# A change to a kernel

A Trainium2 kernel in raw Bass. Each change is traced through the code before it is run; then its result is given, and at the end why.

## The inputs

From the reference program:

~~~python
kernel_name = 'mk_seq_postln_d2_jaxref_r8_070d94'
~~~

The reference program's inputs, by name, type and shape:

~~~text
L0_attn_x: float32 [1, 2048, 128]
L0_attn_Wq: float32 [128, 1024]
L0_attn_Wk: float32 [128, 1024]
L0_attn_Wv: float32 [128, 1024]
L0_attn_Wo: float32 [1024, 128]
L0_attn_bo: float32 [128]
L0_ffn_W1: float32 [512, 128]
L0_ffn_b1: float32 [512]
L0_ffn_W2: float32 [128, 512]
L0_ffn_b2: float32 [128]
L1_attn_qkv_w: float32 [192, 128]
L1_attn_qkv_alpha: float32 [192, 1]
L1_attn_bias_q: float32 [1, 16, 1, 1]
L1_attn_bias_k: float32 [1, 16, 1, 1]
L1_attn_q_alpha: float32 [1, 16, 1, 1]
L1_attn_q_zp: float32 [1, 16, 1, 1]
L1_attn_k_alpha: float32 [1, 16, 1, 1]
L1_attn_k_zp: float32 [1, 16, 1, 1]
L1_attn_v_alpha: float32 [1, 16, 1, 1]
L1_attn_v_zp: float32 [1, 16, 1, 1]
L1_attn_attn_alpha: float32 [1, 16, 1, 1]
L1_attn_attn_zp: float32 [1, 16, 1, 1]
L1_attn_proj_w: float32 [128, 64]
L1_attn_proj_b: float32 [128]
L1_attn_proj_alpha: float32 [128, 1]
L1_ffn_Wg: float32 [128, 16]
L1_ffn_bg: float32 [16]
L1_ffn_W1: float32 [16, 128, 512]
L1_ffn_b1: float32 [16, 512]
L1_ffn_W2: float32 [16, 512, 128]
L1_ffn_b2: float32 [16, 128]
~~~

## The kernel

This version passes the check below. Parts that the changes do not touch are left out, as marked.

~~~python
from contextlib import ExitStack
import numpy as np
import concourse.bass as bass
from concourse import mybir
F32 = mybir.dt.float32
F16 = mybir.dt.float16
BF16 = mybir.dt.bfloat16
I32 = mybir.dt.int32
U32 = mybir.dt.uint32
ALU = mybir.AluOpType
ACT = mybir.ActivationFunctionType
AX = mybir.AxisListType.X
P = 128
S = 2048
D = 128
TILES = S // P
HEADS = 16
HD = 64
PAIRS = HEADS // 2
GROUPS = TILES // 4
RAW_MASK = -8e9
EXP_SCALE = 1.0 / 8.0
VW = 2 * HD + 1
VSTRIDE = VW + 1
ACC = 256
RING = 4
LEAD = 2
class Unit:
    def __init__(self, group, pair):
        self.group = group
        first = 2 * pair
        self.first = pair == 0
        self.last = pair == 2 * group + 1
        r = [max(0, j - 4 * group) for j in (first, first + 1)]
        second = 512 if r[0] == 0 else (4 - r[0]) * P
        self.keys = [(first, r[0], 0), (first + 1, r[1], second)]
        self.width = second + (4 - r[1]) * P
UNITS = [Unit(g, p) for g in range(GROUPS) for p in range(2 * g + 2)]
NU = len(UNITS)
BODY = 2 * NU
def max_jobs(group):
    return [("max", group, r, c) for c in range(group + 1) for r in range(4)]
def job_plan():
    plan = [[] for _ in range(NU)]
    def put(step, ahead, jobs):
        plan[step] += [(ahead, j) for j in jobs]
    m0, m1, m2, m3 = max_jobs(0), max_jobs(1), max_jobs(2), max_jobs(3)
    put(0, 1, [("kq", 0)])
    put(0, 0, m3[0:1])
    put(1, 0, m3[1:3] + [("shift", 2)])
    put(2, 1, [("kq", 1)])
    put(2, 0, m3[3:5])
    put(3, 0, m3[5:7])
    put(4, 1, [("kq", 2)])
    put(4, 0, m3[7:9])
    put(5, 0, m3[9:11])
    put(6, 1, [("kq", 3)])
    put(6, 0, m3[11:13])
    put(7, 0, m3[13:16])
    put(9, 0, [("shift", 3)])
    put(9, 1, [("v", 0)])
    put(10, 1, [("v", 1)] + m0[0:2])
    put(11, 1, m0[2:4] + m1[0:1])
    put(12, 1, m1[1:4])
    put(13, 1, [("shift", 0)] + m1[4:6])
    put(14, 1, m1[6:8] + m2[0:1])
    put(15, 1, m2[1:3])
    put(16, 1, [("shift", 1)] + m2[3:5])
    put(17, 1, m2[5:7])
    put(18, 1, m2[7:10])
# ... lines 71 to 77 stand in the diff
class Job:
    def __init__(self, index, trip, head, what):
        self.bank = index % 2
        self.before = index // 2 + (0 if trip is None else trip * (JOBS_PER_TRIP // 2))
        self.head = head
        self.side = head % 2
        self.kind = what[0]
        self.what = what
        self.trip = trip
    def heads_done(self):
        return self.head if self.trip is None else self.trip * 2 + self.head
    def shifts_done(self, group):
        return self.heads_done() * GROUPS + group
def jobs_of(trip, step):
    if step is None:
        return [Job(i, None, 0, w) for i, w in enumerate(FIRST_JOBS)]
    at = len(FIRST_JOBS)
    for s in range(step):
        at += len(PLAN[s % NU])
    return [Job(at + i, trip, step // NU + ahead, w) for i, (ahead, w) in enumerate(PLAN[step % NU])]
def shift_job(trip, head, group):
    if trip is None:
        return [j for j in jobs_of(None, None) if j.what == ("shift", group)][0], 0
    if group < 2 and head == 0:
        steps, head, back = range(NU, BODY), 2, JOBS_PER_TRIP // 2
    else:
        steps, back = range(BODY), 0
    for s in steps:
        for j in jobs_of(trip, s):
            if j.what == ("shift", group) and j.head == head:
                return j, back
class Memory:
    def __init__(self, nc, kept, ctx):
        def keep(name, shape, dt=F32):
            return kept.enter_context(nc.sbuf_tensor(name, shape, dt))
        def sb(name, shape, dt=F32):
            return ctx.enter_context(nc.sbuf_tensor(name, shape, dt))
        self.psum = kept.enter_context(nc.psum_tensor("psum", [P, 8, 512], F32))
        self.x = keep("x", [P, TILES, D])
        self.heads_out = keep("heads_out", [P, TILES, HEADS * HD])
        self.ident = keep("ident", [P, P])
        self.ident16 = keep("ident16", [P, P], F16)
        self.wo = keep("wo", [P, PAIRS, D])
        self.ffn_w1 = keep("ffn_w1", [P, 4, D])
        self.ffn_w2 = keep("ffn_w2", [P, 4 * D])
        self.ffn_b1 = keep("ffn_b1", [P, 4])
        self.xt_hi = sb("xt_hi", [P, S], F16)
        self.xt_lo = sb("xt_lo", [P, S], F16)
        self.wkq_hi = sb("wkq_hi", [P, HEADS + 1, 2 * HD], F16)
        self.wkq_lo = sb("wkq_lo", [P, HEADS + 1, 2 * HD], F16)
        self.wv_hi = sb("wv_hi", [P, (HEADS + 1) * HD], F16)
        self.wv_lo = sb("wv_lo", [P, (HEADS + 1) * HD], F16)
        self.identb = sb("identb", [P, P], BF16)
        self.mask_ik = sb("mask_ik", [P, P], BF16)
# ... lines 132 to 137 stand in the diff
        self.q_hm = [sb(f"q_hm{i}", [HD + 1, S], F16) for i in range(2)]
        self.v = [sb(f"v{i}", [P, TILES, VSTRIDE], F16) for i in range(2)]
        self.part_max = sb("part_max", [P, 2, 4, 4])
        self.neg_max = sb("neg_max", [P, 2, 4], F16)
        self.prob = [sb(f"prob{i}", [P, 1024]) for i in range(RING)]
        self.prob_hi = [sb(f"prob_hi{i}", [P, 1024], F16) for i in range(RING)]
        self.prob_lo = [sb(f"prob_lo{i}", [P, 1024], F16) for i in range(RING)]
        self.acc_copy = sb("acc_copy", [P, 2, 4, VW])
        self.acc_sum = sb("acc_sum", [P, 2, 4, HD])
        self.inv_sum = sb("inv_sum", [P, 2, 4, 1])
        self.scores = [self.psum[:, 2 * b:2 * b + 2, :].rearrange("p b n -> p (b n)") for b in range(2)]
        self.bank = [self.psum[:, 4 + b, :] for b in range(2)]
        self.acc = [self.psum[:, 6 + b, :] for b in range(2)]
def setup(nc, m, ins, early, sem):
    wraw = [m.heads_out[:, t, :] for t in range(3)]
    loaded, consts, turned, ready = sem("loaded"), sem("consts"), sem("turned"), sem("ready")
    x_loaded = sem("x_loaded")
    cast, moved = sem("cast"), sem("moved")
    with nc.Block() as block:
        @block.sync
        def _(sp):
            sp.dma_start(m.x[:], ins["L0_attn_x"].rearrange("a (t p) d -> p (a t) d", p=P)).then_inc(x_loaded, 16)
            for t, n in enumerate(("L0_attn_Wk", "L0_attn_Wq", "L0_attn_Wv")):
                sp.dma_start(wraw[t], ins[n]).then_inc(loaded, 16)
            sp.dma_start(m.wo[:], ins["L0_attn_Wo"].rearrange("(a p) n -> p a n", p=P)).then_inc(early, 16)
            sp.dma_start(m.ffn_w1[:], ins["L0_ffn_W1"].rearrange("(a p) n -> p a n", p=P)).then_inc(early, 16)
            sp.dma_start(m.ffn_w2[:], ins["L0_ffn_W2"]).then_inc(early, 16)
            with nc.allow_non_contiguous_dma("one small vector, once"):
                sp.dma_start(m.ffn_b1[:], ins["L0_ffn_b1"].rearrange("(a p) -> p a", p=P)).then_inc(early, 16)
        @block.gpsimd
        def _(pool):
            pool.memset(m.ident[:], 0.0).then_inc(consts, 1)
            pool.memset(m.mask_ik[:], 0.0).then_inc(consts, 1)
            pool.memset(m.mask_ki[:], 0.0).then_inc(consts, 1)
            pool.wait_ge(consts, 3)
            pool.affine_select(out=m.ident[:], in_=m.ident[:], compare_op=ALU.not_equal, fill=1.0,
                               base=0, pattern=[[-1, P]], channel_multiplier=1).then_inc(consts, 1)
            pool.affine_select(out=m.mask_ik[:], in_=m.mask_ik[:], compare_op=ALU.is_ge, fill=RAW_MASK,
                               base=0, pattern=[[-1, P]], channel_multiplier=1).then_inc(consts, 1)
            pool.affine_select(out=m.mask_ki[:], in_=m.mask_ki[:], compare_op=ALU.is_ge, fill=RAW_MASK,
                               base=0, pattern=[[1, P]], channel_multiplier=-1).then_inc(consts, 1)
            pool.wait_ge(consts, 4)
            pool.tensor_scalar(m.ident16[:], m.ident[:], 1.0, None, ALU.mult).then_inc(consts, 1)
            pool.tensor_scalar(m.identb[:], m.ident[:], 1.0, None, ALU.mult).then_inc(consts, 1)
            for side in range(2):
                pool.memset(m.v[side][:, :, 2 * HD:VW], 1.0).then_inc(consts, 1)
            for w in (m.wkq_hi[:, HEADS, :], m.wkq_lo[:, HEADS, :], m.wv_hi[:, HEADS * HD:], m.wv_lo[:, HEADS * HD:]):
                pool.memset(w, 0.0).then_inc(consts, 1)
        @block.tensor
        def _(pe):
            pe.wait_ge(consts, 4)
            pe.wait_ge(x_loaded, 16)
            for b in range(4):
                for t in range(4):
                    last = pe.transpose(m.psum[:, b, t * P:(t + 1) * P], m.x[:, 4 * b + t, :], m.ident[:])
                last.then_inc(turned, 1)
        def heads_of(w):
            return w.rearrange("p (h d) -> p h d", d=HD)
        @block.scalar
        def _(act):
            for b in range(4):
                act.wait_ge(turned, b + 1)
                act.activation(m.xt_hi[:, b * 512:(b + 1) * 512], m.psum[:, b, :], ACT.Copy).then_inc(cast, 1)
            act.wait_ge(loaded, 48)
            act.activation(m.wkq_hi[:, 0:HEADS, 0:HD], heads_of(wraw[0]), ACT.Copy).then_inc(cast, 1)
            act.activation(m.wkq_hi[:, 0:HEADS, HD:2 * HD], heads_of(wraw[1]), ACT.Copy).then_inc(cast, 1)
            act.activation(m.wv_hi[:, 0:HEADS * HD], wraw[2], ACT.Copy).then_inc(cast, 1)
        @block.vector
        def _(dve):
            for side in range(2):
                dve.memset(m.k_l1[side][HD:HD + 1, :], 1.0).then_inc(moved, 1)
            for b in range(4):
                dve.wait_ge(cast, b + 1)
                c = slice(b * 512, (b + 1) * 512)
                dve.tensor_tensor(m.xt_lo[:, c], m.psum[:, b, :], m.xt_hi[:, c], ALU.subtract).then_inc(ready, 1)
            dve.wait_ge(loaded, 48)
            for t in range(2):
                dve.wait_ge(cast, 5 + t)
                c = slice(t * HD, (t + 1) * HD)
                dve.tensor_tensor(m.wkq_lo[:, 0:HEADS, c], heads_of(wraw[t]), m.wkq_hi[:, 0:HEADS, c],
                                  ALU.subtract).then_inc(ready, 1)
            dve.wait_ge(cast, 7)
            dve.tensor_tensor(m.wv_lo[:, 0:HEADS * HD], wraw[2], m.wv_hi[:, 0:HEADS * HD],
                              ALU.subtract).then_inc(ready, 1)
def attention(nc, m, sem):
    bank_full = [sem("bank_full0"), sem("bank_full1")]
    bank_free = [sem("bank_free0"), sem("bank_free1")]
    high_done = sem("high_done")
    low_done = sem("low_done")
    kq_spread = sem("kq_spread")
    neg_max_ready = sem("neg_max_ready")
    scores_full = sem("scores_full")
    exp_done = sem("exp_done")
    low_dve = sem("low_dve")
    low_pool = sem("low_pool")
    prob_free = sem("prob_free")
    acc_free = sem("acc_free")
    inv_ready = sem("inv_ready")
    sum_ready = sem("sum_ready")
    norm_done = sem("norm_done")
    def share(u):
# ... lines 239 to 244 stand in the diff
            def run(job):
                full, free = bank_full[job.bank], bank_free[job.bank]
                out = m.bank[job.bank]
                if job.trip is not None or job.before > 0:
                    pe.wait_ge(free, job.before)
                if job.kind == "kq":
                    c = slice(job.what[1] * 512, (job.what[1] + 1) * 512)
                    h = job.heads_done()
                    hi = m.wkq_hi[:, bass.ds(h, 1), :].rearrange("p a n -> p (a n)")
                    lo = m.wkq_lo[:, bass.ds(h, 1), :].rearrange("p a n -> p (a n)")
                    pe.matmul(out, hi, m.xt_hi[:, c], start=True, stop=False)
                    pe.matmul(out, hi, m.xt_lo[:, c], start=False, stop=False)
                    pe.matmul(out, lo, m.xt_hi[:, c], start=False, stop=True).then_inc(full, 1)
                elif job.kind == "v":
                    h = job.heads_done()
                    hi = m.wv_hi[:, bass.ds(h * HD, HD)]
                    lo = m.wv_lo[:, bass.ds(h * HD, HD)]
                    for t in range(8):
                        tok = slice((8 * job.what[1] + t) * P, (8 * job.what[1] + t + 1) * P)
                        o = out[:, t * HD:(t + 1) * HD]
                        pe.matmul(o, m.xt_hi[:, tok], hi, start=True, stop=False)
                        pe.matmul(o, m.xt_hi[:, tok], lo, start=False, stop=False)
                        last = pe.matmul(o, m.xt_lo[:, tok], hi, start=False, stop=True)
                    last.then_inc(full, 1)
                elif job.kind == "max":
                    _, g, r, c = job.what
                    if (g, r, c) == (0, 0, 0):
                        load_wait(pe, job.heads_done() + 1)
                    tile = 4 * g + r
                    q = m.q_hl[job.side][0:HD, tile * P:(tile + 1) * P]
                    width = 512 if c < g else (r + 1) * P
                    k = m.k_hh[job.side][0:HD, c * 512:c * 512 + width]
                    last = pe.matmul(out[:, 0:width], q, k, start=True, stop=(c < g))
                    if c == g:
                        last = pe.matmul(out[:, width - P:width], m.identb[:], m.mask_ik[:],
                                         start=False, stop=True)
                    last.then_inc(full, 1)
                else:
                    g = job.what[1]
                    pe.wait_ge(neg_max_ready, job.shifts_done(g) + 1)
                    for r in range(4):
                        last = pe.matmul(out[0:1, r * P:(r + 1) * P], m.neg_max[:, g % 2, r:r + 1],
                                         m.ident16[:], start=True, stop=True)
                    last.then_inc(full, 1)
            def scores(trip, s):
                u, head = UNITS[s % NU], s // NU
                out = m.scores[s % 2]
                units = s if trip is None else trip * BODY + s
                if trip is not None or s >= 2:
                    pe.wait_ge(exp_done, units - 1)
                if u.first:
                    job, back = shift_job(trip, head, u.group)
                    pe.wait_ge(bank_free[job.bank], job.before - back + 1)
                side = head % 2
                for j, r, col in u.keys:
                    n = (4 - r) * P
                    o = out[:, col:col + n]
                    keys = slice(j * P, (j + 1) * P)
                    queries = slice((4 * u.group + r) * P, (4 * u.group + 4) * P)
                    pe.matmul(o, m.k_hh[side][:, keys], m.q_hl[side][:, queries], start=True, stop=False)
                    if j >= 4 * u.group:
                        pe.matmul(o[:, 0:P], m.identb[:], m.mask_ki[:], start=False, stop=False)
                    last = pe.matmul(o, m.k_l1[side][:, keys], m.q_hm[side][:, queries], start=False, stop=True)
                last.then_inc(scores_full, 1)
            def weigh(trip, s):
                u, side = UNITS[s % NU], s // NU
                pe.wait_ge(low_dve, trip * BODY + s + 1)
                pe.wait_ge(low_pool, trip * BODY + s + 1)
                if u.first:
                    pe.wait_ge(acc_free, trip * 2 * GROUPS + side * GROUPS + u.group + 1)
                for j, first, col in u.keys:
                    for r in range(first, 4):
                        c = slice(col + (r - first) * P, col + (r - first + 1) * P)
                        a = (r % 2) * ACC
                        o = m.acc[r // 2][:, a:a + VW]
                        pe.matmul(o, m.prob_hi[s % RING][:, c], m.v[side][:, j, 0:VW],
                                  start=(j == 0 and r % 2 == 0), stop=False, skip_group_check=True)
                        last = pe.matmul(o[:, HD:VW], m.prob_lo[s % RING][:, c], m.v[side][:, j, HD:VW],
                                         start=False, stop=(j == 4 * u.group + r), skip_group_check=True)
                last.then_inc(prob_free, 1)
            for job in jobs_of(None, None):
                run(job)
            for s in range(LEAD):
                scores(None, s)
            with pe.Fori(0, PAIRS) as trip:
                for s in range(BODY):
                    jobs = jobs_of(trip, s)
                    half = (len(jobs) + 1) // 2
                    for job in jobs[:half]:
                        run(job)
                    scores(trip, s + LEAD)
                    for job in jobs[half:]:
                        run(job)
                    weigh(trip, s)
        @block.scalar
        def _(act):
            def run(job):
                full, free = bank_full[job.bank], bank_free[job.bank]
                src = m.bank[job.bank]
# ... lines 344 to 357 stand in the diff
                                   ACT.Copy).then_inc(free, 1)
            def exp_high(trip, s):
                u = UNITS[s % NU]
                n = s if trip is None else trip * BODY + s
                act.wait_ge(scores_full, n + 1)
                act.wait_ge(prob_free, n + 1)
                act.activation(m.prob_hi[s % RING][:, 0:u.width], m.scores[s % 2][:, 0:u.width], ACT.Exp,
                               scale=EXP_SCALE)
            def exp_full(s):
                u = UNITS[s % NU]
                act.activation(m.prob[s % RING][:, 0:u.width], m.scores[s % 2][:, 0:u.width], ACT.Exp,
                               scale=EXP_SCALE).then_inc(exp_done, 1)
            def copy_acc(trip, s):
                g = UNITS[s % NU].group
                n = trip * 2 * GROUPS + (s // NU) * GROUPS + g
                act.wait_ge(prob_free, trip * BODY + s + 1 + RING)
                act.wait_ge(norm_done, n + 1)
                for b in range(2):
                    src = m.acc[b].rearrange("p (t n) -> p t n", n=ACC)[:, :, 0:VW]
                    last = act.activation(m.acc_copy[:, g % 2, 2 * b:2 * b + 2, :], src, ACT.Copy)
                last.then_inc(acc_free, 1)
            for job in jobs_of(None, None):
                run(job)
            for s in range(LEAD - 1):
                exp_high(None, s)
                exp_full(s)
            with act.Fori(0, PAIRS) as trip:
                for s in range(BODY):
                    exp_high(trip, s + LEAD - 1)
                    if s > 0 and UNITS[(s - 1) % NU].last:
                        copy_acc(trip, s - 1)
                    for job in jobs_of(trip, s):
                        run(job)
                    exp_full(s + LEAD - 1)
                copy_acc(trip, BODY - 1)
        @block.vector
        def _(dve):
# ... lines 395 to 402 stand in the diff
                    width = 512 if c < g else (r + 1) * P
                    dve.tensor_reduce(m.part_max[:, g % 2, r, c:c + 1], src[:, 0:width], AX, ALU.max).then_inc(free, 1)
                    if (r, c) == (3, g):
                        dve.wait_ge(free, job.before + 1)
# ... lines 407 to 422 stand in the diff
                c = slice(0, share(u))
                b = s % RING
                dve.tensor_tensor(m.prob_lo[b][:, c], m.prob[b][:, c], m.prob_hi[b][:, c],
                                  ALU.subtract).then_inc(low_dve, 1)
            def invert(trip, s):
                g = UNITS[s % NU].group
                n = trip * 2 * GROUPS + (s // NU) * GROUPS + g
                dve.wait_ge(acc_free, n + 2)
                dve.reciprocal(m.inv_sum[:, g % 2, :, :], m.acc_copy[:, g % 2, :, 2 * HD:VW]).then_inc(inv_ready, 1)
            for job in jobs_of(None, None):
                run(job)
            with dve.Fori(0, PAIRS) as trip:
                for s in range(BODY):
                    low(trip, s)
                    for job in jobs_of(trip, s):
                        run(job)
                    if s > 0 and UNITS[(s - 1) % NU].last:
                        invert(trip, s - 1)
                invert(trip, BODY - 1)
        @block.gpsimd
        def _(pool):
            def low(trip, s):
                u = UNITS[s % NU]
                pool.wait_ge(exp_done, trip * BODY + s + 1)
                c = slice(share(u), u.width)
                b = s % RING
                pool.tensor_tensor(m.prob_lo[b][:, c], m.prob[b][:, c], m.prob_hi[b][:, c],
                                   ALU.subtract).then_inc(low_pool, 1)
            def normalise(trip, s):
                u, side = UNITS[s % NU], s // NU
                g = u.group
                n = trip * 2 * GROUPS + side * GROUPS + g
                pool.wait_ge(inv_ready, n + 1)
                a = m.acc_copy[:, g % 2, :, :]
                pool.tensor_tensor(m.acc_sum[:, g % 2, :, :], a[:, :, 0:HD], a[:, :, HD:2 * HD],
                                   ALU.add).then_inc(sum_ready, 1)
                pool.wait_ge(sum_ready, n + 1)
# ... lines 460 to 471 stand in the diff
        @block.sync
        def _(sp):
            def spread(heads, side):
                hi, lo = m.kq_hi, m.kq_lo
                for dst, src in ((m.k_hh[side][0:HD, :], hi[0:HD, :]), (m.q_hl[side][0:HD, :], hi[HD:P, :]),
# ... lines 477 to 490 stand in the diff
FF = 512
FT = FF // P
Q1 = 64
H1 = 4
SCALE1 = H1 ** -0.5
EXPERTS = 16
CAP = S // EXPERTS
ROW = D + 1
YE = 4
SLOTS = 8
G = 512
PARAMS = ["L1_attn_bias_q", "L1_attn_bias_k", "L1_attn_q_alpha", "L1_attn_k_alpha", "L1_attn_v_alpha",
          "L1_attn_q_zp", "L1_attn_k_zp", "L1_attn_v_zp", "L1_attn_attn_alpha", "L1_attn_attn_zp"]
BQ, BK, QA, KA, VA, QZ, KZ, VZ, AA, AZ = range(10)
class Chain:
    def __init__(self, engine, sem, base=0):
        self.engine, self.sem, self.base, self.count = engine, sem, base, 0
    def mark(self, instruction):
        instruction.then_inc(self.sem, 1)
        self.count += 1
    def wait(self):
        self.engine.wait_ge(self.sem, self.base + self.count)
    def step(self, instruction):
        self.mark(instruction)
        self.wait()
def moments(dve, c, stats, mv):
    c.mark(dve.tensor_tensor(mv[:, :, 0:2], stats[:, :, 1:3], stats[:, :, 4:6], ALU.add))
    c.step(dve.tensor_tensor(mv[:, :, 2:3], stats[:, :, 1:2], stats[:, :, 4:5], ALU.subtract))
    c.step(dve.scalar_tensor_tensor(mv[:, :, 3:4], mv[:, :, 2:3], 0.25, mv[:, :, 2:3], ALU.mult, ALU.mult))
    c.mark(dve.tensor_scalar(mv[:, :, 0:1], mv[:, :, 0:1], 0.5, None, ALU.mult))
    c.step(dve.scalar_tensor_tensor(mv[:, :, 1:2], mv[:, :, 1:2], 1.0 / D, mv[:, :, 3:4], ALU.mult, ALU.add))
class Tail:
    def __init__(self, nc, m, ctx):
        def sb(name, shape, dt=F32):
            return ctx.enter_context(nc.sbuf_tensor(name, shape, dt))
        self.nc = nc
        self.ew1 = sb("ew1", [P, SLOTS, FF])
        self.ew2 = sb("ew2", [P, SLOTS, FT, D])
        self.eb2 = sb("eb2", [P, EXPERTS, D])
        self.x2 = sb("x2", [P, TILES, D])
        self.x2t = sb("x2t", [P, 2, S], F16)
        self.wkq1 = sb("wkq1", [P, 3 * Q1], F16)
        self.ext = sb("ext", [P, 2, GROUPS])
        self.ext1 = sb("ext1", [P, 2])
        self.row = sb("row", [1, 10, HEADS])
        self.aw_row = sb("aw_row", [1, 3 * Q1])
        self.bad = sb("bad", [1, 1], I32)
        self.y1 = m.x
        self.free = m.heads_out[:].rearrange("p t n -> p (t n)")
        self.ones = sb("ones", [P, P])
        self.bo_b = sb("bo_b", [P, D])
        self.b2_b = sb("b2_b", [P, D])
        self.pb_b = sb("pb_b", [P, D])
        self.bg_b = sb("bg_b", [P, EXPERTS])
        self.pw = sb("pw", [P, Q1])
        self.pa = sb("pa", [P, 1])
    def scope(self, ctx):
        self.sb = lambda name, shape, dt=F32: ctx.enter_context(self.nc.sbuf_tensor(name, shape, dt))
def load_expert(queue, t, ins, e):
    s = e % SLOTS
    queue.dma_start(t.ew1[:, s, :], ins["L1_ffn_W1"][e, :, :]).then_inc(t.w_loaded[s], 16)
    queue.dma_start(t.ew2[:, s, :, :], ins["L1_ffn_W2"][e, :, :].rearrange("(f p) n -> p f n", p=P))\
        .then_inc(t.w_loaded[s], 16)
def layer0_rest(nc, m, t, ins, early, sem):
    sb = t.sb
# ... lines 556 to 590 left out
    halves = lambda bank: bank.bitcast(F16)
# ... lines 592 to 616 left out
    def low_o(engine, g, j):
        n = g * 8 + j
        engine.wait_ge(ot_hi_done, n + 1)
        return engine.tensor_tensor(ot_lo[n % 3][:].rearrange("p a n -> p (a n)"), ot[n % 3][:],
                                    ot_hi[n % 3][:].rearrange("p a n -> p (a n)"), ALU.subtract)
    with nc.Block() as block:
        @block.sync
        def _(sp):
            with nc.allow_non_contiguous_dma("small parameters, once"):
                sp.dma_start(t.bo_b[:], ins["L0_attn_bo"].partition_broadcast(P)).then_inc(bo_loaded, 16)
                sp.dma_start(qkv[:], ins["L1_attn_qkv_w"].rearrange("(a p) n -> p a n", p=Q1)).then_inc(qkv_loaded, 16)
                sp.dma_start(qkv_a[:], ins["L1_attn_qkv_alpha"].rearrange("(a p) n -> p a n", p=Q1))\
                    .then_inc(qkv_loaded, 16)
                sp.dma_start(t.b2_b[:], ins["L0_ffn_b2"].partition_broadcast(P)).then_inc(b2_loaded, 16)
# ... lines 631 to 637 left out
                for dst, src in loads:
                    sp.dma_start(dst, src).then_inc(loaded, 16)
            for e in range(SLOTS):
                load_expert(sp, t, ins, e)
            sp.wait_ge(loaded, 16 * len(loads))
        @block.tensor
        def _(pe):
# ... lines 645 to 682 left out
            def range_product(g):
# ... lines 684 to 686 left out
                tok = slice(g * G, (g + 1) * G)
# ... lines 688 to 725 left out
            def step(g):
                ffn, norm, projection = g >= 0, g + 1 < GROUPS, g + 2 < GROUPS
                def half(j):
                    if projection:
# ... lines 730 to 766 left out
        def _(act):
            act.wait_ge(early, 16 * 4)
            act.activation(wo_hi[:], m.wo[:], ACT.Copy).then_inc(wo_hi_done, 1)
            def high_o(g, j):
                act.wait_ge(o_turned, g * 8 + j + 1)
                b = (g * 8 + j) % 3
                act.activation(ot_hi[b][:].rearrange("p a n -> p (a n)"), turned_o[b], ACT.Copy)
                act.activation(ot[b][:], turned_o[b], ACT.Copy).then_inc(ot_hi_done, 1)
# ... lines 775 to 777 left out
            def high_x(g, n):
                act.wait_ge(x_ready[n], g + 1)
                x = x1[:] if n == 0 else t.x2[:, g * 4:g * 4 + 4, :]
                act.activation(x_hi[n][:], x, ACT.Copy).then_inc(x_hi_done[n], 1)
            def place_x(g, n):
                dst = x1t[g % 2][:] if n == 0 else t.x2t[:, :, g * G:(g + 1) * G]
                act.wait_ge(x_turned[n], g + 1)
                act.activation(dst, halves(x_bank).rearrange("p (a n) -> p a n", a=2), ACT.Copy).then_inc(xt_done[n], 1)
# ... lines 786 to 792 left out
            act.activation(w1t[:], halves(up_bank[0])[:, 0:FF], ACT.Copy)
            act.activation(w2t[:].rearrange("p a n -> p (a n)"), halves(up_bank[1])[:, 0:FF], ACT.Copy)\
                .then_inc(w_placed, 1)
            def step(g):
                ffn, norm, projection = g >= 0, g + 1 < GROUPS, g + 2 < GROUPS
                def half(j):
                    if projection:
# ... lines 800 to 826 left out
                else:
                    act.wait_ge(w_turned, 2)
                    act.activation(t.wkq1[:], halves(down_bank)[:, 0:3 * Q1], ACT.Copy).then_inc(w_placed, 1)
# ... lines 830 to 832 left out
        def _(dve):
# ... lines 834 to 840 left out
            dve.tensor_tensor(wo_lo[:], m.wo[:], wo_hi[:], ALU.subtract).then_inc(wo_lo_done, 1)
# ... lines 842 to 858 left out
            def norm(g, n, x):
# ... lines 860 to 866 left out
                for k in range(4):
                    last = dve.tensor_scalar(x[:, k, :], r[n][:, k, :], mv[:, k, 0:1], rstd[:, k:k + 1],
                                             ALU.subtract, ALU.mult)
# ... lines 870 to 873 left out
                dve.tensor_tensor(x_lo[n][:], x, x_hi[n][:], ALU.subtract).then_inc(x_lo_done[n], 1)
# ... lines 875 to 905 left out
        def _(pool):
            pool.sem_inc(y_read, 1)
# ... lines 908 to 921 left out
            def low_up(g, f):
                pool.wait_ge(up_done, g * FT + f + 1)
                pool.tensor_tensor(up_lo[:, f, :], up[:, f, :], up_hi[:, f, :], ALU.subtract).then_inc(up_lo_done, 1)
            def step_of(g):
                ffn, projection = g >= 0, g + 2 < GROUPS
                def half(j):
                    if projection:
# ... lines 929 to 944 left out
def attention1_check(nc, m, t, sem):
    sb = t.sb
# ... lines 947 to 950 left out
    empty = t.free[:, 0:TILES * ROW].rearrange("p (a n) -> p a n", n=ROW)
    zero_done, filled = sem("c_zero"), sem("c_filled")
    t.rows_in = nc.dram_tensor("expert_rows", (S, ROW), F32, kind="Internal").ap()
    t.rows_out = nc.dram_tensor("expert_out", (S, D), F32, kind="Internal").ap()
    full, chain, asked, expd = (sem("c_full"), sem("c_chain"), sem("c_asked"), sem("c_exp"))
    with nc.Block() as block:
        @block.tensor
        def _(pe):
            for k in range(2):
                last = turn_rows(pe, m.psum[0:1, 4, k * P:(k + 1) * P], t.ext1[:, k:k + 1], m.ident[:])
            last.then_inc(full, 1)
        @block.vector
        def _(dve):
# ... lines 964 to 968 left out
            dve.wait_ge(full, 1)
            for k in range(2):
# ... lines 971 to 978 left out
                c.step(dve.tensor_tensor(q, q, both(prm[:, 2:4, :]), ALU.subtract))
# ... lines 980 to 982 left out
            c.step(dve.tensor_tensor(mag[:, 2, Q1:P], v[:, 0, Q1:P], v[:, 1, Q1:P], ALU.subtract))
# ... lines 984 to 1006 left out
        def _(sp):
            sp.wait_ge(zero_done, 2)
            sp.dma_start(t.rows_in.rearrange("(e c) d -> c e d", c=P), empty[:]).then_inc(filled, 16)
            sp.dma_start(t.rows_out.rearrange("(e c) d -> c e d", c=P), empty[:, :, 0:D]).then_inc(filled, 16)
            sp.wait_ge(filled, 32)
# ... lines 1012 to 1015 left out
def attention1_general(nc, m, t, sem):
    sb = t.sb
    qt = t.free[0:Q1, 0:3 * S].rearrange("p (a n) -> p a n", n=S)
# ... lines 1019 to 1030 left out
    e = t.free[:, 3 * S:4 * S]
    at = t.free[:, 4 * S:5 * S]
# ... lines 1033 to 1043 left out
    with nc.Block() as block:
# ... lines 1045 to 1056 left out
        def _(pe):
            taken = pe.value_load(t.bad[0:1, 0:1], min_val=0, max_val=1)
            with pe.If(taken):
# ... lines 1060 to 1065 left out
                for k in range(3):
                    if k:
                        pe.wait_ge(dve_done, 12 + 6 * k)
                    for c in range(4):
                        o = m.psum[0:Q1, c, :]
                        w = t.wkq1[:, k * Q1:(k + 1) * Q1]
                        tok = slice(c * G, (c + 1) * G)
# ... lines 1073 to 1115 left out
        def _(dve):
            taken = dve.value_load(t.bad[0:1, 0:1], min_val=0, max_val=1)
            with dve.If(taken):
# ... lines 1119 to 1137 left out
                for k in range(3):
# ... lines 1139 to 1146 left out
                    c.step(dve.tensor_scalar(x, x, col(12), col(6), ALU.subtract, ALU.mult))
# ... lines 1148 to 1161 left out
                with dve.Fori(0, HEADS) as h:
                    with dve.Fori(0, TILES) as i:
# ... lines 1164 to 1176 left out
                        c.step(dve.tensor_scalar(e[:], e[:], -ROUND, hp[:, 2:3], ALU.add, ALU.subtract))
# ... lines 1178 to 1192 left out
def experts(nc, m, t, ins, out, sem):
    sb = t.sb
# ... lines 1195 to 1202 left out
    x3t = t.free[:, 0:S]
# ... lines 1204 to 1211 left out
    before = sb("e_before", [P, TILES + 1, EXPERTS], BF16)
# ... lines 1213 to 1226 left out
    back = t.free[:, S:2 * S].rearrange("p (a n) -> p a n", n=D)
# ... lines 1228 to 1251 left out
    def tiles(g):
        return slice(4 * g, 4 * g + 4)
    with nc.Block() as block:
        @block.sync
        def _(sp):
            sp.dma_start(wg[:], ins["L1_ffn_Wg"]).then_inc(loaded, 16)
            sp.dma_start(b1r[:], ins["L1_ffn_b1"]).then_inc(loaded, 16)
            sp.wait_ge(scattered, 16 * TILES)
            for b in range(4):
                src = rows_in[4 * b * P:(4 * b + 4) * P, :].rearrange("(e c) d -> c e d", c=P)
                sp.dma_start(xe[:, tiles(b), :], src).then_inc(xe_loaded[b], 16)
            for e in range(EXPERTS - SLOTS):
                sp.wait_ge(down_done, e + 1)
                load_expert(sp, t, ins, e + SLOTS)
            for i in range(YE):
                sp.wait_ge(y_sent[i], 16 * (EXPERTS // YE))
            for g in range(GROUPS):
                src = rows_out[4 * g * P:(4 * g + 4) * P, :].rearrange("(t p) d -> p t d", p=P)
                sp.dma_start(back[:, tiles(g), :], src).then_inc(back_loaded[g], 16)
            for g in range(GROUPS):
                sp.wait_ge(out_ready, g + 1)
                dst = out[:, 4 * g * P:(4 * g + 4) * P, :].rearrange("a (t p) d -> p (a t) d", p=P)
                sp.dma_start(dst, r[:, tiles(g), :]).then_inc(stored, 16)
            sp.wait_ge(stored, 16 * GROUPS)
# ... lines 1276 to 1296 left out
        def _(act):
# ... lines 1298 to 1300 left out
            act.activation(b1[:].rearrange("p e f -> p f e"), m.psum[:, 6, 0:FT * EXPERTS].rearrange("p (f e) -> p f e", e=EXPERTS),
                           ACT.Copy).then_inc(b1_placed, 1)
            for g in range(GROUPS):
                act.wait_ge(x3_turned, g + 1)
                act.activation(x3t[:, g * G:(g + 1) * G], m.psum[:, g, :], ACT.Copy).then_inc(x3_placed, 1)
            act.wait_ge(lm_ready, GROUPS)
            act.activation(ex[:], lm[:], ACT.Exp).then_inc(exp_done, 1)
            for b in range(4):
                act.wait_ge(xe_turned, b + 1)
                act.activation(xet[:, b * G:(b + 1) * G], m.psum[:, b, :], ACT.Copy).then_inc(xe_placed, 1)
# ... lines 1311 to 1323 left out
        def _(pe):
# ... lines 1325 to 1340 left out
            def count(g):
                pe.wait_ge(hot_ready, g + 1)
                pe.matmul(count_bank[g % 2], tri[:], hot[:, tiles(g), :].rearrange("p a n -> p (a n)"), start=True, stop=False)
                pe.matmul(count_bank[g % 2], onesb[:], before[:, tiles(g), :].rearrange("p a n -> p (a n)"),
# ... lines 1345 to 1385 left out
        def _(dve):
# ... lines 1387 to 1391 left out
            c.step(dve.memset(before[:, 0, :], 0.0))
# ... lines 1393 to 1396 left out
            def normed(g):
                for k in range(4 * g, 4 * g + 4):
                    last = dve.tensor_scalar(x3[:, k, 0:D], r[:, k, :], mv[:, k, 0:1], rstd[:, k:k + 1],
                                             ALU.subtract, ALU.mult)
                last.then_inc(x3_ready, 1)
            def choose(g):
# ... lines 1403 to 1411 left out
                dve.tensor_tensor(lm[:, s, :], logit[:, s, :], top[:, s, 0:1].broadcast_to([P, 4, EXPERTS]),
                                  ALU.subtract).then_inc(lm_ready, 1)
# ... lines 1414 to 1417 left out
                for k in range(4 * g + 1, 4 * g + 5):
                    last = dve.tensor_tensor(before[:, k, :], before[:, k - 1, :], hot[:, k - 1, :], ALU.add)
# ... lines 1420 to 1464 left out
            def finish(g):
                dve.wait_ge(last_dev, g + 1)
                c.step(dve.reciprocal(rstd[:, tiles(g)], dev[:, tiles(g)]))
                for k in range(4 * g, 4 * g + 4):
                    last = dve.tensor_scalar(r[:, k, :], r[:, k, :], mv[:, k, 0:1], rstd[:, k:k + 1],
                                             ALU.subtract, ALU.mult)
# ... lines 1471 to 1484 left out
        def sem(name):
            return kept.enter_context(nc.semaphore(name))
# ... lines 1487 to 1498 left out
def kernel(**inputs):
# ... lines 1500 to 1503 left out
    for name in INPUTS:
        a = np.ascontiguousarray(inputs[name])
        arrays[f"in_{name}"] = a
        ins[name] = nc.dram_tensor(f"in_{name}", a.shape, mybir.dt.from_np(a.dtype), kind="ExternalInput").ap()
    out = nc.dram_tensor("out_x", (1, S, D), F32, kind="ExternalOutput").ap()
# ... lines 1509 to 1511 left out
~~~

## The check

Each version is built for the chip and then run in the instruction-level simulator with its race detector on. The run must end, and the outputs must be finite and agree with the reference within bounds. A version can fail by a data race, a semaphore race, a deadlock, NaN or inf, wrong values, a read of memory that it has not written, or a refusal by the build. The simulator fills memory that was never written with NaN and refuses most reads of bytes that still belong to an earlier tile. The race detector takes semaphore waits and drains, with what follows from them, as order. Queue order serves between TensorE's matmuls and transposes, except in the row-tile case below; on another engine it does not order a compute instruction's write after an earlier compute instruction's read, whatever the distance. It also counts as data races, when nothing orders them, two engines on one PSUM bank and 32-partition quadrant, reads included; two matmuls from different row tiles of one tiling mode into one bank and quadrant; and two Pool instructions in which different Q7 cores both read or both write the same 16 partitions, the cores being counted from each operand's start partition. A wait on an engine's compute instruction covers its earlier compute instructions. Most reads of SBUF or PSUM bytes last written under another tensor's name are refused, padding included.

## Change 1, to the kernel above

~~~diff
--- before.py
+++ after.py
@@ -71,7 +71,6 @@
     put(19, 1, m2[10:12])
     return plan
 PLAN = job_plan()
-LAST_KQ = [(1, ("kq", 3)) in step for step in PLAN].index(True)
 FIRST_JOBS = [what for step in PLAN for ahead, what in step if ahead]
 JOBS_PER_TRIP = 2 * sum(len(p) for p in PLAN)
 assert JOBS_PER_TRIP % 2 == 0
@@ -132,6 +131,7 @@
         self.mask_ki = sb("mask_ki", [P, P], BF16)
         self.kq_hi = sb("kq_hi", [P, S], F16)
         self.kq_lo = sb("kq_lo", [P, S], F16)
+        self.full = sb("full", [P, 512])
         self.k_hh = [sb(f"k_hh{i}", [P, S], F16) for i in range(2)]
         self.q_hl = [sb(f"q_hl{i}", [P, S], F16) for i in range(2)]
         self.k_l1 = [sb(f"k_l1{i}", [HD + 1, S], F16) for i in range(2)]
@@ -239,6 +239,8 @@
         return u.width * 9 // 640 * 32
     def load_wait(engine, count):
         engine.wait_ge(kq_spread, 96 * count)
+    def projection(job):
+        return job.what[1] + (4 if job.kind == "v" else 0)
     with nc.Block() as block:
         @block.tensor
         def _(pe):
@@ -344,14 +346,19 @@
                 if job.kind == "max":
                     return
                 act.wait_ge(full, job.before + 1)
+                if job.kind in ("kq", "v"):
+                    n = job.heads_done() * 6 + projection(job)
+                    if projection(job) == 0 and not (job.trip is None):
+                        load_wait(act, job.heads_done())
+                    act.wait_ge(low_done, n + 1)
                 if job.kind == "kq":
-                    c = slice(job.what[1] * 512, (job.what[1] + 1) * 512)
-                    if job.what[1] == 0 and not (job.trip is None):
-                        load_wait(act, job.heads_done())
-                    act.activation(m.kq_hi[:, c], src, ACT.Copy).then_inc(high_done, 1)
+                    act.activation(m.kq_hi[:, job.what[1] * 512:(job.what[1] + 1) * 512], src, ACT.Copy)
                 elif job.kind == "v":
-                    v = m.v[job.side][:, 8 * job.what[1]:8 * job.what[1] + 8, HD:2 * HD]
-                    act.activation(v, src.rearrange("p (t d) -> p t d", d=HD), ACT.Copy).then_inc(high_done, 1)
+                    act.activation(m.v[job.side][:, 8 * job.what[1]:8 * job.what[1] + 8, HD:2 * HD],
+                                   src.rearrange("p (t d) -> p t d", d=HD), ACT.Copy)
+                if job.kind in ("kq", "v"):
+                    act.activation(m.full[:], src, ACT.Copy).then_inc(high_done, 1)
+                    act.sem_inc(free, 1)
                 else:
                     g = job.what[1]
                     act.activation(m.q_hm[job.side][HD:HD + 1, g * 512:(g + 1) * 512], src[0:1, :],
@@ -395,8 +402,6 @@
             def run(job):
                 full, free = bank_full[job.bank], bank_free[job.bank]
                 src = m.bank[job.bank]
-                if job.kind == "shift":
-                    return
                 if job.kind == "max":
                     _, g, r, c = job.what
                     dve.wait_ge(full, job.before + 1)
@@ -407,16 +412,6 @@
                         dve.wait_ge(bank_free[1 - job.bank], job.before + job.bank)
                         dve.tensor_reduce(m.neg_max[:, g % 2, :], m.part_max[:, g % 2, :, 0:g + 1], AX, ALU.max,
                                           negate=True).then_inc(neg_max_ready, 1)
-                    return
-                k = job.what[1] + (4 if job.kind == "v" else 0)
-                dve.wait_ge(high_done, job.heads_done() * 6 + k + 1)
-                if job.kind == "kq":
-                    c = slice(job.what[1] * 512, (job.what[1] + 1) * 512)
-                    dve.tensor_tensor(m.kq_lo[:, c], src, m.kq_hi[:, c], ALU.subtract).then_inc(free, 1)
-                else:
-                    t = slice(8 * job.what[1], 8 * job.what[1] + 8)
-                    dve.tensor_tensor(m.v[job.side][:, t, 0:HD], src.rearrange("p (t d) -> p t d", d=HD),
-                                      m.v[job.side][:, t, HD:2 * HD], ALU.subtract).then_inc(free, 1)
             def low(trip, s):
                 u = UNITS[s % NU]
                 dve.wait_ge(exp_done, trip * BODY + s + 1)
@@ -460,12 +455,28 @@
                 out = m.heads_out[:, 4 * g:4 * g + 4, bass.ds(trip * 2 * HD + side * HD, HD)]
                 pool.tensor_tensor(out, m.acc_sum[:, g % 2, :, :],
                                    m.inv_sum[:, g % 2, :, :].broadcast_to([P, 4, HD]), ALU.mult).then_inc(norm_done, 1)
+            def run(job):
+                if job.kind not in ("kq", "v"):
+                    return
+                pool.wait_ge(high_done, job.heads_done() * 6 + projection(job) + 1)
+                if job.kind == "kq":
+                    c = slice(job.what[1] * 512, (job.what[1] + 1) * 512)
+                    pool.tensor_tensor(m.kq_lo[:, c], m.full[:], m.kq_hi[:, c], ALU.subtract).then_inc(low_done, 1)
+                else:
+                    t = slice(8 * job.what[1], 8 * job.what[1] + 8)
+                    pool.tensor_tensor(m.v[job.side][:, t, 0:HD], m.full[:].rearrange("p (t d) -> p t d", d=HD),
+                                       m.v[job.side][:, t, HD:2 * HD], ALU.subtract).then_inc(low_done, 1)
             pool.sem_inc(prob_free, RING)
+            pool.sem_inc(low_done, 1)
             pool.sem_inc(acc_free, 1)
             pool.sem_inc(norm_done, 2)
+            for job in jobs_of(None, None):
+                run(job)
             with pool.Fori(0, PAIRS) as trip:
                 for s in range(BODY):
                     low(trip, s)
+                    for job in jobs_of(trip, s):
+                        run(job)
                     if s > 1 and UNITS[(s - 2) % NU].last:
                         normalise(trip, s - 2)
                 normalise(trip, BODY - 1)
@@ -477,14 +488,11 @@
                                  (m.k_hh[side][HD:P, :], hi[0:HD, :]), (m.q_hl[side][HD:P, :], lo[HD:P, :]),
                                  (m.k_l1[side][0:HD, :], lo[0:HD, :]), (m.q_hm[side][0:HD, :], hi[HD:P, :])):
                     sp.dma_start(dst, src).then_inc(kq_spread, 16)
-            last = [j for j in jobs_of(None, None) if j.kind == "kq"][-2:]
-            for j in last:
-                sp.wait_ge(bank_free[j.bank], j.before + 1)
+            sp.wait_ge(low_done, 4 + 1)
             spread(0, 0)
             with sp.Fori(0, PAIRS) as trip:
                 for head in range(2):
-                    for j in [j for j in jobs_of(trip, head * NU + LAST_KQ) if j.kind == "kq"]:
-                        sp.wait_ge(bank_free[j.bank], j.before + 1)
+                    sp.wait_ge(low_done, (trip * 2 + head + 1) * 6 + 4 + 1)
                     spread(None, (head + 1) % 2)
 ROUND = 12582912.0
 EPS = 1e-5
~~~

### Trace

1. The hunks, in order.
 - `LAST_KQ` is removed.
 - SBUF tensor `full`, [P, 512] F32, is added.
 - Helper `projection(job)` is added: 0..3 for kq, 4..5 for v.
 - ScalarE `run`: waits on `low_done`, writes `kq_hi` or the high half of `v`, copies the bank into `full` with `high_done`, then `act.sem_inc(free, 1)`. The shift stays under `else`.
 - VectorE `run`: the low halves and their `.then_inc(free, 1)` go; only max jobs remain.
 - Pool: a new `run` writes `kq_lo` or `v` low from `full`; `low_done` starts at 1; first jobs and loop jobs are added.
 - Sync: waits on `low_done` replace waits on `bank_free`.

2. `LAST_KQ` and legality. `LAST_KQ` was printed only in the sync loop, which no longer uses it. Pool now reads `m.full` and `m.kq_hi`, or `m.full` and `m.v`, all in SBUF, so the ban on GpSimd touching PSUM is respected. The v view of `full` is 8 × 64 = 512 elements and matches `v[:, t, 0:HD]`.

3. Space. `full` costs 2048 bytes per partition. Kept tensors sum to 82,704 bytes. The printed attention tensors with `full` add 112,464, giving 195,168 against about 208 KiB usable on trn2. It fits, as far as the printed allocations go.

4. Does the `low_done` count deadlock at the start? Pool performs `sem_inc(low_done, 1)`, so it is 1. First kq job: heads 0, n = 0, ScalarE waits for 1, proceeds, and makes `high_done` 1. Pool waits 0 + 0 + 1 = 1, subtracts, and `low_done` becomes 2. Job kq 1 waits for 2. Through v 1, n = 5 needs 6, met after five lows. The prologue closes at `low_done` 7, `high_done` 6.

5. A loop trip. In trip 0, step 0, kq 0 has head 0 + 1, so n = 6 and ScalarE needs 7, which holds. Steps 0, 2, 4, 6, 9 and 10 carry one projection each, in `projection` order, so the next n is always one higher. In trip 7, head 1, heads_done is 16: n runs 96..101, and weight slot 16 is the zero slot set up in `setup`. Pool's step s first does `low`, needing `exp_done` trip*BODY + s + 1, produced by ScalarE one step earlier (or in the prologue for s = 0 of trip 0). `normalise(s-2)` needs VectorE's invert at step s − 1, itself fed by `copy_acc` there. No engine waits on its own later step, so no cycle appears.

6. Sync counts. `spread(0, 0)` needs `low_done` 5, which is 1 plus four kq lows. In the loop, trip 0 head 0 needs 6 + 4 + 1 = 11: 1 + 6 prologue lows + 4. Trip 7 head 1 needs 96 + 5 = 101, met by that head's fourth kq. Since the Pool low waited on `high_done`, the DMAs also see `kq_hi`. Overwriting `k_hh` of the other side is ordered through the kq matmul, `full`, ScalarE and Pool, because PE matmuls complete in order and that kq follows the last scores of the earlier head.

7. Can `full`, `kq_hi` or `kq_lo` be overwritten early? ScalarE's next write to `full` waits for the previous Pool subtract by `act.wait_ge(low_done, n + 1)`. For kq 0 in the loop, `load_wait(act, job.heads_done())` waits for the earlier spread's 96 per head, so the DMAs have read both kq buffers; Pool inherits that order through `high_done`. These accesses are ordered.

8. Does PE see the Pool half of `v`? `weigh` waits `low_pool` trip*BODY + s + 1. The v jobs sit at steps 9 and 10 of the previous head, before Pool's `low` at step 20 or 0, and a wait on an engine's compute instruction covers its earlier compute instructions. The high half follows through `high_done`. The overwrite of the side last used by the previous head is behind `exp_high`'s `prob_free` wait: at step 9 that wait asks for `weigh` of step 6, past the other head's last one.

9. Who now protects the PSUM bank? Formerly the last reader was VectorE's subtract, carrying `.then_inc(free, 1)` itself. Now both readers are ScalarE: `act.activation(m.kq_hi[...], src, ACT.Copy)` and `act.activation(m.full[:], src, ACT.Copy).then_inc(high_done, 1)`. The engine-attached increment goes to `high_done`, while `free` comes from the separate `act.sem_inc(free, 1)`. No wait stands between the copy and that increment.

10. Does the standalone increment mean completion? The Trainium skill's PSUM page separates engine instructions from sequencer-only ones, semaphore operations included. It says an increment on a trailing sequencer instruction can fire once the earlier engine instruction is dispatched, while it still runs. The same applies here: after `act.wait_ge(low_done, n + 1)` passes, two activations are pushed and `free` can rise while both still read bank 4 or 5.

11. Does another line delay PE? Prologue: kq 0 is index 0, bank 0, before 0; kq 2 is index 2, bank 0, before 1. PE waits only `pe.wait_ge(free, job.before)`, that is `bank_free0` ≥ 1, then issues `pe.matmul(out, hi, m.xt_hi[:, c], start=True, stop=False)` into the same bank. PE `run` for kq waits on neither `high_done` nor `low_done`. kq 1 in between uses the other bank and its matmul waits on nothing from ScalarE. So kq 2's write is unordered against kq 0's read into `full`, in all quadrants.

12. Is the count of `free` otherwise intact? Each kq or v job gives one from ScalarE, each max one from VectorE, each shift one from ScalarE. `(r, c) == (3, g)` waits on the other bank for the preceding max, unaffected. The loop's projections repeat step 11's exposure at their next same-bank job.

13. Weighing. Slot counts, space and the Pool hand-off close. The remaining opening is the bank release: a sequencer increment with no wait or drain between does not cover the PSUM reads just ahead of it, and PE relies on that alone at each projection's next same-bank job, from the third job on. The first expected failure is a data race between ScalarE's read and TensorE's write on bank 4. Doubt remains only over whether the detector takes `sem_inc` as an instruction whose wait covers earlier ScalarE work.

Verdict before the run: it fails with a data race (chance of passing: 24 in 100).

### Result

The version failed with a data race.

~~~text
PsumBankConflict: PSUM bank conflict (core 0): PE WRITE(psum) and the earlier Activation READ(psum) both use PSUM bank 4, partitions 0-31, and nothing orders them: the earlier instruction is Activation instruction #9 and engine PE is only synchronized with Activation instructions through #7.
Prior Instruction I-1828 : ACT Activation out=[dt.float32@full_set:[[512, 128], [1, 512]]] in=[dt.float32@psum_set+2048:[[4096, 128], [1, 512]], 0, 1, 0] func=ActivationFunctionType.Copy  update:S[high_done]++1
Current Instruction I-163 :  PE Matmult wait:S[bank_free0]>=1 out=[dt.float32@psum_set+2048:[[4096, 128], [1, 512]]] in=[dt.float16@xt_hi_set+1024:[[2048, 128], [1, 512]], dt.float16@wkq_hi_set:[[2176, 128], [1, 128]]] start_tensor_calc=True stop_tensor_calc=False tile_size=(128, 128) tile_position=(0, 0) 
~~~

## Trying a fix

Steps 9 to 11 found this fault: Activation #9 is the bank 4 copy into `full`, carrying only `high_done`, while Matmult I-163's `bank_free0` >= 1 rests on the bare `act.sem_inc(free, 1)`, covering Activation only through #7. A wait on `high_done` must precede that shared increment.

~~~diff
--- before.py
+++ after.py
@@ -359,4 +359,5 @@
                 if job.kind in ("kq", "v"):
                     act.activation(m.full[:], src, ACT.Copy).then_inc(high_done, 1)
+                    act.wait_ge(high_done, n + 1)
                     act.sem_inc(free, 1)
                 else:
~~~

Each projection's copy into `full` raises `high_done` to n + 1, so the new wait holds `free` until both bank reads have completed, in the first jobs and in the loop. ScalarE waits only on its own earlier instruction, so no cycle arises, and no count or space changes. The risk is that the detector does not carry order through a sequencer increment, or that a hazard in the Pool hand-off was hidden. Chance of passing: 80 in 100.

The patched version passed the check.

The run confirms that the added wait orders both bank reads before `free`, and that no second fault was hidden; the patched version was not run on a chip. It cures the fault and keeps the change, but ScalarE now waits for each projection copy to complete before it goes on. "must precede" is too strong: attaching the release to the copy would also serve. Activation #7 is the last of the seven in `setup`, so the increment covered neither copy.

## Why change 1 failed

The rule is from the Trainium skill's PSUM page: semaphore operations are sequencer instructions, and an increment on a trailing one can fire once earlier engine work is dispatched. The release must be carried by the last read or by a later engine instruction or drain on the same engine, or follow a drain on that engine or a wait for the read's completion. Before the change it sat on VectorE's subtract, the last read, ordered after ScalarE's by `high_done`.

A chip would be exposed too: that page has a TensorE write and a ScalarE read on one bank and quadrant raise `PSUM_COLLISION`. Not run.

The trace in hindsight. The verdict was right. Steps 9 to 11 decided it and hold: the release is a separate instruction, and kq 2 waits on nothing else from ScalarE.

The counts recompute: `low_done` is 7 and `high_done` 6 after the prologue, and sync needs 11 in the first pass and 101 in the last. The patched version leaves them as they are, since its wait asks for n + 1, which the copy just issued supplies.

Step 13's open doubt is settled: with no wait between, the checker does not let `sem_inc` cover earlier ScalarE work. With the wait it accepts the same increment. Step 12's repeats in the loop did not get their own message; the patched version covers them through the same line. Step 3 rests on the printed allocations, as it says.

To carry over. When a change moves the last PSUM read to another engine, check that the bank-release increment is attached to that read or to a later engine instruction or drain on its engine, or follows a drain on that engine or a wait that covers the read's completion. A bare `sem_inc` behind the read, with no such wait or drain between, is not enough.
